# A change to a kernel

A Trainium2 kernel in raw Bass. Each change is traced through the code before it is run; then its result is given, and at the end why.

## The inputs

From the reference program:

~~~python
kernel_name = 'mk_xattn_ffn_d1_seqx_r2_6e580a'
~~~

The reference program's inputs, by name, type and shape:

~~~text
x: float32 [4, 2048, 512]
ctx_1024: float32 [4, 154, 512]
L0_xattn_Wq: float32 [512, 512]
L0_xattn_bq: float32 [512]
L0_xattn_Wk: float32 [512, 512]
L0_xattn_bk: float32 [512]
L0_xattn_Wv: float32 [512, 512]
L0_xattn_bv: float32 [512]
L0_xattn_Wo: float32 [512, 512]
L0_xattn_bo: float32 [512]
L0_ffn_w1: float32 [2048, 512]
L0_ffn_conv_w: float32 [2048, 1, 3]
L0_ffn_conv_b: float32 [2048]
L0_ffn_w2: float32 [512, 2048]
~~~

## The kernel

This version passes the check below. Parts that the changes do not touch are left out, as marked.

~~~python
from contextlib import ExitStack
import concourse.bass as bass
from concourse import mybir
ALU = mybir.AluOpType
ACT = mybir.ActivationFunctionType
AX = mybir.AxisListType
F32 = mybir.dt.float32
F16 = mybir.dt.float16
F8 = mybir.dt.float8e4
P = 128
HALF = 1536.0
ROUND = 1.5 * 2.0 ** 23
WS = 256.0
MASKED = -60000.0
EPS = 1e-5
QMAX = 127.0
def build(nc, x, ctx_in, Wq, bq, Wk, bk, Wv, bv, Wo, bo, w1, conv_w, conv_b, w2, out):
    NBATCH, L, D = x.shape
    S = ctx_in.shape[1]
    CH = w1.shape[0]
    HD = 32
    NG = D // P
    J = P // HD
    H = NG * J
    KT = D // P
    CT = CH // P
    TB = 512
    TT = TB // P
    BPB = L // TB
    NB = NBATCH * BPB
    S0, S1 = P, S - P
    SK = NBATCH * S
    SA = S0 + HD
    PAIR = 2 * S
    CG = CT // 4
    NS = NG * (J + 1)
# ... lines 37 to 39 left out
    kh_d = nc.dram_tensor("kh_scratch", (P, NG, SK), F16).ap()
    kl_d = nc.dram_tensor("kl_scratch", (P, NG, SK), F16).ap()
    v_d = nc.dram_tensor("v_scratch", (SK, D), F32).ap()
    def at(t, per, k):
        return t * per + k
    with ExitStack() as ctx:
        def sb(name, shape, dt):
            return ctx.enter_context(nc.sbuf_tensor(name, shape, dt))
        def sem(name):
            return ctx.enter_context(nc.semaphore(name))
# ... lines 50 to 107 left out
        ps = ctx.enter_context(nc.psum_tensor("ps", [P, 8, 512], F32))
        A = [ps[:, i, :] for i in range(6)]
        F = [ps[:, 6 + i, :] for i in range(2)]
        TURN = [A[0], A[1], A[4], A[5]]
        SPREAD = [A[5], A[4], F[0], F[1]]
        def halves(bank, n):
            return bank.bitcast(F16)[:, 0:n]
        def xq_half(k):
            return A[4 + k // 2].bitcast(F16)[:, (k % 2) * TB:(k % 2 + 1) * TB]
        def hq(c):
            return h[:, c, :].bitcast(F16)[:, 0:2 * TB:2]
        def hlq(i):
            return osb[:, i, :].bitcast(F16)[:, 0:2 * D:2]
        def ah(k):
            return pexp[:].rearrange("p a t -> p (a t)").bitcast(F16)[:, k * TB:(k + 1) * TB]
        def al(k):
            return osb[:, k, :].bitcast(F16)[:, 0:2 * TB:2]
        stage = h[:].rearrange("p c t -> p (c t)")
        wnat = stage[:, 0:4 * KT * D].rearrange("p (w i k) -> p w i k", w=4, i=KT)
        w1nat = stage.rearrange("p (c k) -> p c k", k=D)
        w2nat = stage.rearrange("p (i c) -> p i c", c=CH)
        w1tern = stage.bitcast(F16)[:, 0:2 * CT * D:2].rearrange("p (c k) -> p c k", k=D)
        w2tern = stage.bitcast(F16)[:, 0:2 * CT * D:2].rearrange("p (i c) -> p i c", c=CH)
# ... lines 131 to 140 left out
        V_AT = (0, 1, 2, 3, 0)
# ... lines 142 to 157 left out
        w_sum = sem("w_sum")
        w_nat = sem("w_nat")
        w_tp = sem("w_tp")
        w_out = sem("w_out")
        w_cs = sem("w_cs")
# ... lines 163 to 185 left out
        rb_ok = sem("rb_ok")
        at_ok = sem("at_ok")
        ah_ok = sem("ah_ok")
        al_ok = sem("al_ok")
        op_ok = sem("op_ok")
        x2_ok = sem("x2_ok")
# ... lines 192 to 220 left out
        CONSTS = 17 + 3 + 2 + J + NG * (2 + J) + 1
        block = ctx.enter_context(nc.Block())
        SILUS = (range(0, 0), range(0, 2), range(2, 5), range(5, 8), range(8, 11), range(11, CT))
        LASTU = 11
        class Share:
            def __init__(self, pool, pool_last):
                self.tiles = {True: pool, False: pool_last}
            def pool(self, s):
                return self.tiles[not isinstance(s, int) or s < NB]
            def dve(self, s):
                return tuple(c for c in range(CT) if c not in self.pool(s))
            def done(self, s, c):
                of_slot = self.pool if c in self.pool(s) else self.dve
                here = of_slot(s).index(c) + 1
                if isinstance(s, int) and s >= NB:
                    return (NB - 2) * len(of_slot(0)) + (s - NB) * len(of_slot(s)) + here
                return at(s, len(of_slot(s)), here - 2 * len(of_slot(s)))
        TAP = Share((0, 1, 2, 3, 4, 5, 6, 8, 9, 10, 11, 12, 13, 14, 15), (0, 1, 2, 4, 5, 6, 8, 9, 10, 12, 14))
        SCALE = Share((0, 2, 4, 5, 7, 8, 10, 12, 13, 15), (2, 5, 8, 11, 14))
        def score_tiles(c):
            n = LASTU + 1
            return range(NS * c // n, NS * (c + 1) // n) if c < n else range(0)
        def slots(eng, slot):
            for s in range(-1, BPB - 1):
                slot(s, s % BPB, s // BPB)
            with eng.Fori(0, NBATCH - 1) as b:
                for j in range(BPB):
                    slot(b * BPB + (BPB - 1 + j), (BPB - 1 + j) % BPB, None, b)
            for s in range(NB - 1, NB + 2):
                slot(s, s % BPB, s // BPB)
        def s_is(s, n):
            return isinstance(s, int) and s == n
        def stages(s):
            if isinstance(s, int):
                return s + 1 < NB, 0 <= s < NB, 2 <= s
            return True, True, True
        @block.sync
        def _(sp):
# ... lines 259 to 266 left out
                sp.dma_start(cw[:], conv_w.rearrange("(c p) o k -> p c (o k)", p=P)).then_inc(small_in, 16)
                sp.dma_start(cb[:], conv_b.rearrange("(c p) -> p c", p=P)).then_inc(small_in, 16)
            sp.wait_ge(bias_ok, 3)
            low = pm[0:1, :, :].rearrange("p a t -> p (a t)").bitcast(F16).rearrange("p (a t) -> p a t", a=4)
            sp.dma_start(brow[1:2, :, :], low[:, 0:2]).then_inc(biaslo_in, 16)
            sp.dma_start(kvrow[1:2, :, :], low[:, 2:4]).then_inc(biaslo_in, 16)
            def load_x(t, ring):
                sp.dma_start(xr[:, ring], xf[bass.ds(t * TB, TB), :].rearrange("(i p) d -> p i d", p=P)
                             ).then_inc(x_in, 16)
            sp.wait_ge(su_tp, 2 * KT)
            load_x(0, 0)
            for k in range(NG):
                sp.wait_ge(su_kvl, 2 * (k + 1))
                kb = khl[:, (k % 2) * 2 * SK:(k % 2 + 1) * 2 * SK]
                sp.dma_start(kh_d[:, k, :], kb[:, 0:SK]).then_inc(k_out[k % 2], 16)
                sp.dma_start(kl_d[:, k, :], kb[:, SK:2 * SK]).then_inc(k_out[k % 2], 16)
                if k == 0:
                    sp.wait_ge(su_tp, 2 * KT + 4 * KT)
                c = slice(k * CG, (k + 1) * CG)
                sp.dma_start(w1nat[:, c], w1.rearrange("(c p) k -> p c k", p=P)[:, c]).then_inc(w_nat, 16)
            sp.wait_ge(su_kvh, 2 * NG + 1)
            for b in range(NBATCH):
                sp.dma_start(v_d[b * S + P:(b + 1) * S, :], vsb[b * HD:b * HD + S1, V_AT[0], :]).then_inc(v_out[0], 16)
            for b in range(NBATCH):
                sp.wait_ge(su_kvh, 2 * NG + 1 + b + 1)
                sp.dma_start(v_d[b * S:b * S + P, :], vsb[:, V_AT[b + 1], :]).then_inc(v_out[1], 16)
            for q in k_out + v_out:
                sp.wait_ge(q, 64)
            sp.wait_ge(const_ok, CONSTS)
            def fetch_kb(b):
                for j in range(J):
                    sp.dma_start(kB[j * HD:(j + 1) * HD, :, j * S:(j + 1) * S],
                                 kh_d[j * HD:(j + 1) * HD, :, bass.ds(b * S, S)]).then_inc(kb_in, 16)
            def fetch_kv(b):
                for j in range(J):
                    for part, src_d in enumerate((kh_d, kh_d, kl_d)):
                        sp.dma_start(kst[part * HD:(part + 1) * HD, j:H:J, 0:S],
                                     src_d[j * HD:(j + 1) * HD, :, bass.ds(b * S, S)]).then_inc(kv_in, 16)
                sp.dma_start(vm[:], v_d[bass.ds(b * S, P), :]).then_inc(kv_in, 16)
                for j in range(J):
                    sp.dma_start(vt[j * HD:j * HD + S1, :, j * HD:(j + 1) * HD],
                                 v_d[bass.ds(b * S + P, S1), :].rearrange("s (g j d) -> s g j d", g=NG, j=J)[:, :, j, :]
                                 ).then_inc(kv_in, 16)
            def slot(s, m, b_static, b=None):
                do_q, do_a, do_f = stages(s)
                nxt = None
                if m == BPB - 1 and do_q:
                    nxt = b + 1 if b is not None else b_static + 1
                if do_q:
                    if not isinstance(s, int) or s >= 3:
                        sp.wait_ge(stored, at(s, 16, -32))
                    if s_is(s, 1):
                        sp.wait_ge(su_kv, 2 * NG + 1 + NBATCH)
                    if not s_is(s, -1):
                        load_x(s + 1, (m + 1) % 4)
                if s_is(s, -1):
                    sp.wait_ge(w_tp, CT)
                    for i in range(KT):
                        sp.dma_start(w2nat[:, i], w2[i * P:(i + 1) * P, :]).then_inc(w_nat, 16)
                if nxt is not None:
                    if b is not None:
                        sp.wait_ge(sq_ok, at(s, 16, 16))
                    fetch_kb(nxt)
                    if b is not None:
                        sp.wait_ge(pv_ok, at(s, NS, NS))
                    fetch_kv(nxt)
                if do_q:
                    sp.wait_ge(qh_ok, at(s, NG, 2 * NG))
                    sp.wait_ge(ql_ok, at(s, NG, 2 * NG))
                    if do_a:
                        sp.wait_ge(s_ok, at(s, NS, NS))
                    for j in range(J):
                        for part, which in enumerate((0, 1, 0)):
                            sp.dma_start(qs[part * HD:(part + 1) * HD, j:H:J, :],
                                         qhl[j * HD:(j + 1) * HD, which, :, :]).then_inc(q_in, 16)
                    sp.wait_ge(mtc, at(s, 1, 2))
                    sp.dma_start(qs[3 * HD:3 * HD + 1, :, :], negmT[:]).then_inc(m_in, 16)
                if do_f:
                    if s_is(s, NB + 1):
                        for i in range(TT):
                            sp.wait_ge(out_ok, at(s, 4, i + 1 - 8))
                            sp.dma_start(of[(s - 2) * TB + i * P:(s - 2) * TB + (i + 1) * P, :],
                                         xr[:, (m + 2) % 4, i, :]).then_inc(stored, 16)
                        return
                    sp.wait_ge(out_ok, at(s, 4, 4 * -1))
                    sp.dma_start(of[bass.ds((s - 2) * TB, TB), :].rearrange("(i p) d -> p i d", p=P),
                                 xr[:, (m + 2) % 4]).then_inc(stored, 16)
            slot(-1, BPB - 1, -1)
            slot(0, 0, 0)
            slot(1, 1, 0)
            slot(2, 2, 0)
            with sp.Fori(0, NBATCH - 1) as b:
                for j in range(BPB):
                    slot(b * BPB + (BPB - 1 + j), (BPB - 1 + j) % BPB, None, b)
            for s in range(NB - 1, NB + 2):
                slot(s, s % BPB, s // BPB)
            sp.wait_ge(stored, 16 * (NB - 1) + 16 * TT)
        @block.gpsimd
        def _(pool):
            gp = nc.gpsimd
            gp.memset(identf[:], 0.0).then_inc(const_ok, 1)
            gp.memset(identh[:], 0.0).then_inc(const_ok, 1)
            gp.memset(onesf[:], 1.0).then_inc(const_ok, 1)
            gp.memset(zmain[:], 0.0).then_inc(const_ok, 1)
            gp.memset(ztail[:], 0.0).then_inc(const_ok, 1)
            gp.memset(sel[:], 0.0).then_inc(const_ok, 1)
            gp.memset(maskq[:], 0.0).then_inc(const_ok, 1)
            gp.memset(maskk[:], 0.0).then_inc(const_ok, 1)
            gp.memset(maskt[:], 0.0).then_inc(const_ok, 1)
            gp.memset(negh[:], -HALF).then_inc(const_ok, 1)
            gp.memset(onesh[:], 1.0).then_inc(const_ok, 1)
            gp.memset(mhalf[:], -0.5).then_inc(const_ok, 1)
            gp.memset(kB[:], 0.0).then_inc(const_ok, 1)
            gp.memset(vt[:], 0.0).then_inc(const_ok, 1)
            gp.memset(kst[:], 0.0).then_inc(const_ok, 1)
            gp.memset(xe[:], 0.0).then_inc(const_ok, 1)
            gp.memset(se[:], 0.0).then_inc(const_ok, 1)
            pool.wait_ge(const_ok, 17)
            written = [17]
            def one_by_one():
                written[0] += 1
                pool.wait_ge(const_ok, written[0])
# ... lines 389 to 417 left out
            def slot(s, m, b_static, b=None):
                do_q, do_a, do_f = stages(s)
                for c in range(CT):
                    if do_q and c == 5:
                        pool.wait_ge(ln1, at(s, 7, 10))
                        gp.tensor_tensor(nw1[:, 1, :], nw1[:, 0, :], mhalf[:], ALU.pow).then_inc(pw1, 1)
                    if do_f and c in TAP.pool(s):
                        pool.wait_ge(c1_ok, at(s, CT, c + 1 - 2 * CT))
                        right = g[:, c % 4, 2:TB + 2]
# ... lines 427 to 429 left out
                if do_a:
                    for k in range(NG):
                        pool.wait_ge(ah_ok, at(s, NG, k + 1))
                        gp.tensor_tensor(al(k), osb[:, k, :], ah(k), ALU.subtract).then_inc(al_ok, 1)
                if do_f:
                    pool.wait_ge(r2c, at(s, 1, -1))
                    for c in SCALE.pool(s):
# ... lines 437 to 442 left out
        def _(pe):
            mm, tp = nc.tensor.matmul, nc.tensor.transpose
            pe.wait_ge(const_ok, CONSTS)
            def split_products(bank, terms, **kw):
                n = len(terms)
                for i, (a, b_) in enumerate(terms):
                    r = mm(bank, a, b_, start=i == 0, stop=i == n - 1, **kw)
                return r
            n = 0
            def bank_free(n):
                if n >= 4:
                    pe.wait_ge(su_hi, n - 3)
                    pe.wait_ge(su_lo, n - 3)
# ... lines 456 to 473 left out
            def w_sums(w):
                pe.wait_ge(w_step, 9 * w + 2)
                mm(F[w][:, 0:1], onesf[:], mw[:, w, 0:1], start=True, stop=True).then_inc(w_sum, 1)
            def w_turn(w, c):
                if c == 0:
                    pe.wait_ge(w_step, 9 * w + 8)
                if w or c >= 2:
                    pe.wait_ge(w_out, w * CT + c - 1)
                bank = halves(F[c % 2], 512)
                for k in range(KT):
                    src_ = w1tern[:, c, k * P:(k + 1) * P] if w == 0 else w2tern[:, k, c * P:(c + 1) * P]
                    r = tp(bank[:, k * P:(k + 1) * P], src_, identh[:])
                r.then_inc(w_tp, 1)
            def w_colsums(w):
                pe.wait_ge(w_out, (w + 1) * CT)
                if w == 0:
                    for c in range(CT):
                        for k in range(KT):
                            r = mm(F[0][:, c:c + 1], w1T[:, k, c * P:(c + 1) * P], negh[:, 0:1], start=k == 0, stop=k == KT - 1)
                else:
                    for c in range(CT):
                        r = mm(F[0][0:1, :], onesh[:, 0:1], w2T[:, c, :], start=c == 0, stop=c == CT - 1)
                r.then_inc(w_cs, 1)
# ... lines 497 to 511 left out
            for b_ in range(-1, NBATCH):
                if n >= 2 * NG + 2:
                    pe.wait_ge(su_kvh, n - 1)
                else:
                    pe.wait_ge(su_kvl, n - 1)
                for bb in range(NBATCH) if b_ < 0 else (b_,):
                    lo_, hi_ = (bb * S + P, (bb + 1) * S) if b_ < 0 else (bb * S, bb * S + P)
                    at_ = bb * HD if b_ < 0 else 0
                    kw = dict(tile_position=(0, at_)) if b_ < 0 else {}
                    terms = [(ctxT[:, c, i, lo_:hi_], WvT[:, a, i, :])
                             for i in range(KT) for a, c in ((0, 0), (0, 1), (1, 0))]
# ... lines 523 to 529 left out
            def slot(s, m, b_static, b=None):
                do_q, do_a, do_f = stages(s)
                ffn_before = not isinstance(s, int) or s >= 3
                batch = None
                if do_a and m == 0:
                    batch = b + 1 if b is not None else b_static
                def score(i):
                    gi, j = divmod(i, J + 1)
                    bank = A[i % 3]
                    if i < 3:
                        if i == 0:
# ... lines 541 to 545 left out
                            if batch is not None:
                                pe.wait_ge(kv_in, at(batch, 272, 272))
                    else:
                        pe.wait_ge(e_ok, at(s, NS, i - 2))
                    first = m == 0
                    if j < J:
                        hh = gi * J + j
                        r = mm(bank, kst[:, hh, 0:P], qs[0:3 * HD + 1, hh, :], start=True, stop=True)
                        if first:
                            r = mm(bank[:, 0:S], identh[:], maskk[:], start=False, stop=True, skip_group_check=True)
                    else:
                        for q in range(J):
                            hh = gi * J + q
# ... lines 559 to 563 left out
                def pv(i):
# ... lines 565 to 571 left out
                    if j < J:
# ... lines 573 to 575 left out
                        r = mm(z[rows, :], zmain[:, gi, :], pr, start=gi == 0, stop=False,
                               tile_position=(0, j * HD), skip_group_check=True)
                    else:
                        mm(o, vt[:, gi, :], pr, start=False, stop=True, skip_group_check=True)
                        r = mm(z, ztail[:, gi, :], pr, start=False, stop=gi == NG - 1, skip_group_check=True)
                    r.then_inc(pv_ok, 1)
                def carry(bank):
                    mm(bank[:, 0:2], negh[:], onesh[:, 0:2], start=True, stop=True)
                def mm1_halo():
                    if ffn_before:
                        pe.wait_ge(out_ok, at(s, 4, 4 - 12))
                    pe.wait_ge(edge, at(s, 5, 2 - 10))
                    carry(F[0])
                    for c in range(CT):
                        for k in range(KT):
                            r = mm(F[0][:, 2 * c:2 * c + 2], w1T[:, k, c * P:(c + 1) * P], xe[:, k, :],
                                   start=k == 0, stop=k == KT - 1)
                    r.then_inc(halo_ok, 1)
                def mm1(c):
                    if c == 1:
                        pe.wait_ge(edge, at(s, 5, 4 - 10))
                    elif c >= 2:
                        pe.wait_ge(g_ok, at(s, 2 * CT, 2 * (c - 1) - 4 * CT))
                    elif ffn_before:
                        pe.wait_ge(out_ok, at(s, 4, 3 - 12))
                    if c or ffn_before:
                        carry(F[(c + 1) % 2])
                    for k in range(KT):
                        r = mm(F[(c + 1) % 2], w1T[:, k, c * P:(c + 1) * P], xqT[:, m % 2, k, :], start=k == 0, stop=k == KT - 1)
                    r.then_inc(h1_ok, 1)
                def turn_x(ks):
                    for k in ks:
                        if k == 0:
                            pe.wait_ge(xn_ok, at(s, TT, 2 * TT))
                            if do_a:
                                pe.wait_ge(e_ok, at(s, NS, NS))
                        if k == 3 and do_a:
                            pe.wait_ge(o_ok, at(s, NG, 3))
                        for i in range(TT):
                            r = tp(A[k][:, i * P:(i + 1) * P], xn[:, i, k * P:(k + 1) * P], identf[:])
                        r.then_inc(xt_ok, 1)
                def project_q(k):
                    if k == 0:
                        pe.wait_ge(xth, at(s, KT, 2 * KT))
                        pe.wait_ge(xtl, at(s, KT, 2 * KT))
                    terms = [(WqT[:, a, i, k * P:(k + 1) * P], hl[:, c, i, :])
                             for i in range(KT) for a, c in ((0, 0), (0, 1), (1, 0))]
                    terms.append((brow[:, 0, k * P:(k + 1) * P], onesh[0:2, :]))
                    split_products(A[k], terms).then_inc(q_ok, 1)
                def spread_sums():
                    pe.wait_ge(rz_ok, at(s, 1, 1))
                    pe.wait_ge(o_ok, at(s, NG, NG))
                    for k in range(NG):
                        if k == 2 and do_f:
                            pe.wait_ge(g_ok, at(s, 2 * CT, -2 * CT))
                        if k == 2 and s_is(s, 1):
                            pe.wait_ge(w_step, 18)
                        mm(SPREAD[k], sel[:, k, :], rz[:], start=True, stop=True).then_inc(rb_ok, 1)
                def project_out(i, k):
                    if i == 0 and k == 0:
                        pe.wait_ge(ah_ok, at(s, NG, NG))
                        pe.wait_ge(al_ok, at(s, NG, NG))
                    if i >= 2 and k == 0:
                        pe.wait_ge(x2_ok, at(s, TT, i - 1))
                    bank = A[4 + i % 2]
                    for a, part in ((0, ah), (0, al), (1, ah)):
                        mm(bank, part(k)[:, i * P:(i + 1) * P], WoT[:, a, k, :], start=k == 0 and a == 0 and part is ah, stop=False)
                    if k == KT - 1:
                        mm(bank, onesh[0:2, 0:P], brow[:, 1, :], start=False, stop=True).then_inc(op_ok, 1)
                def query_scores(i, k):
                    mq = (m + 1) % BPB
                    n = i * NG + k
                    if n == 0:
                        if m == BPB - 1:
                            pe.wait_ge(kb_in, at(b + 1 if b is not None else b_static + 1, 64, 64))
                        pe.wait_ge(qh_ok, at(s, NG, 2 * NG))
                        pe.wait_ge(ql_ok, at(s, NG, 2 * NG))
                    if n >= 2:
                        pe.wait_ge(mx_ok, at(s, 16, 16 + n - 1))
                    masked = mq == 0 and i < 2
                    for half in range(2):
                        bank = A[2 * (n % 2) + half][:, 0:PAIR]
                        r = mm(bank, qhl[:, 0, k, i * P:(i + 1) * P], kB[:, k, half * PAIR:(half + 1) * PAIR],
                               start=True, stop=not masked)
                        if masked:
                            r = mm(bank, identh[:], maskq[:, i].rearrange("p a s -> p (a s)"), start=False, stop=True)
                    r.then_inc(sq_ok, 1)
                def turn_maxima():
                    pe.wait_ge(mx_ok, at(s, 16, 32))
                    bank = halves(A[0], TB)
                    for i in range(TT):
                        r = tp(bank[0:H, i * P:(i + 1) * P], negm[:, i, :], identh[:])
                    r.then_inc(mt_ok, 1)
                def turn_xq():
                    for k in range(KT):
                        if k == 0:
                            pe.wait_ge(xq_ok, at(s, TT, TT))
                        bank = xq_half(k)
                        for i in range(TT):
                            r = tp(bank[:, i * P:(i + 1) * P], hlq(i)[:, k * P:(k + 1) * P], identh[:])
                        r.then_inc(xqt_ok, 1)
                def spread_row():
                    if do_q:
                        pe.wait_ge(mx_ok, at(s, 16, 32))
                    pe.wait_ge(dgs_ok, at(s, 1, 1))
                    for i in range(TT):
                        r = mm(A[1][:, i * P:(i + 1) * P], onesf[:], dgs[:, i, :], start=True, stop=True)
                    r.then_inc(sr_ok, 1)
                def turn_pm():
                    pe.wait_ge(pm_ok, at(s, 2, 2 - 4))
                    for i in range(TT):
                        for k in range(2):
                            r = tp(F[i // 2][:, (2 * (i % 2) + k) * P:(2 * (i % 2) + k + 1) * P], pm[:, k, i * P:(i + 1) * P], identf[:])
                    r.then_inc(pmt_ok, 1)
                def spread_scales():
                    pe.wait_ge(fm, at(s, 6, 6 - 12))
                    for i in range(TT):
                        r = mm(F[0][:, i * P:(i + 1) * P], onesf[:], dgr[:, i, :], start=True, stop=True)
                    r.then_inc(r2_ok, 1)
                def mm2(i, tiles=range(CT)):
                    bank = F[(i + 1) % 2]
                    if tiles[0] == 0:
                        if i == 0:
                            pe.wait_ge(hq_ok, at(s, CT, -CT))
                        if i >= 2:
                            pe.wait_ge(out_ok, at(s, 4, i - 1 - 8))
                        mm(bank, negh[0:1, :], csum2[:], start=True, stop=False)
                    for c in tiles:
                        r = mm(bank, hq(c)[:, i * P:(i + 1) * P], w2T[:, c, :], start=False, stop=c == CT - 1)
                    if tiles[-1] == CT - 1:
                        r.then_inc(y_ok, 1)
                for c in range(CT):
                    if do_f and c != LASTU + 2:
                        mm1(c)
                        if c == 0:
                            mm1_halo()
                        if c == LASTU + 1:
                            mm1(c + 1)
                    if do_a:
                        for i in score_tiles(c):
                            score(i)
                            if i >= 2:
                                pv(i - 2)
                    if s_is(s, -1) and c == LASTU + 2:
                        w_sums(0)
                    if s_is(s, 0) and c == 8:
                        pe.wait_ge(w_step, 9)
                        w_sums(1)
                    if s_is(s, 1):
                        w_turn(1, c)
                        if c == CT - 1:
                            w_colsums(1)
                    if do_q and c == LASTU + 1:
                        turn_x(range(KT))
                    if do_a and c == LASTU + 1:
                        for i in range(NS - 2, NS):
                            pv(i)
                for k in range(NG):
                    if do_q:
                        project_q(k)
                    if do_a and k == 1:
                        spread_sums()
                if s_is(s, -1):
                    for k in range(CT):
                        w_turn(0, k)
                    w_colsums(0)
                for i in range(2):
                    if do_a:
                        for k in range(KT):
                            project_out(i, k)
                    if do_f:
                        if i == 0:
                            turn_pm()
                        else:
                            spread_scales()
                for i in range(TT):
                    for k in range(NG):
                        if do_q:
                            query_scores(i, k)
                        if do_a and i < 2:
                            project_out(i + 2, k)
                        if do_f and i == 2:
                            mm2(0, range(CG * k, CG * (k + 1)))
                        if do_f and i == 3 and k == 1:
                            mm2(2)
                    if do_f and i == 2:
                        mm2(1)
                if do_a:
# ... lines 764 to 766 left out
                if do_a:
                    spread_row()
                if do_f:
                    mm2(3)
            slot(-1, BPB - 1, -1)
# ... lines 772 to 780 left out
        def _(act):
            def copy(o, i, **kw):
                return nc.scalar.activation(o, i, ACT.Copy, **kw)
# ... lines 784 to 803 left out
            for b_ in range(-1, NBATCH):
# ... lines 805 to 807 left out
                if b_ == 3:
                    act.wait_ge(v_out[0], 64)
                for rows in (slice(bb * HD, bb * HD + S1) for bb in range(NBATCH)) if b_ < 0 else (slice(0, P),):
                    r = copy(vsb[rows, V_AT[b_ + 1], :], A[2 + n % 2][rows, :], scale=1.0 / WS)
                r.then_inc(su_kvh, 1)
                n += 1
            act.wait_ge(small_in, 32)
            def slot(s, m, b_static, b=None):
                do_q, do_a, do_f = stages(s)
                def exp(i):
                    act.wait_ge(s_ok, at(s, NS, i + 1))
                    if i >= 3:
                        act.wait_ge(pv_ok, at(s, NS, i - 2))
                    nc.scalar.activation(pexp[:, i % 3, :], A[i % 3], ACT.Exp).then_inc(e_ok, 1)
                def o_copy(k):
                    act.wait_ge(pv_ok, at(s, NS, (J + 1) * (k + 1)))
                    if k == 0 and not (isinstance(s, int) and s == 0):
                        act.wait_ge(xqt_ok, at(s, KT, 0))
                    if k == 0 and isinstance(s, int) and s == 0:
                        for q in v_out:
                            act.wait_ge(q, 64)
                    copy(osb[:, k, :], A[3 + 2 * (k % 2)]).then_inc(o_ok, 1)
                def tap0(c):
                    act.wait_ge(g_ok, at(s, 2 * CT, 2 * (c + 1) - 4 * CT))
                    if c == 0:
                        if isinstance(s, int) and s == 2:
                            act.wait_ge(w_tp, 2 * CT)
                        else:
                            act.wait_ge(y_ok, at(s, TT, -2 * TT))
                    nc.scalar.activation(h[:, c, :], g[:, c % 4, 0:TB], ACT.Identity, bias=cb[:, c:c + 1],
                                         scale=cw[:, c, 0:1]).then_inc(c0_ok, 1)
                def silu(c):
                    act.wait_ge(c2p_ok if c in TAP.pool(s) else c2_ok, TAP.done(s, c))
                    nc.scalar.activation(h[:, c, :], h[:, c, :], ACT.Silu).then_inc(si_ok, 1)
                def r2_copy():
                    act.wait_ge(r2_ok, at(s, 1, -1))
                    copy(r2[:], F[0]).then_inc(r2c, 1)
                def rounded(c):
                    act.wait_ge(u_ok if c in SCALE.pool(s) else v_ok, SCALE.done(s, c))
                    copy(hq(c), h[:, c, :], bias=HALF).then_inc(hq_ok, 1)
                def normalise1():
                    act.wait_ge(ln1, at(s, 7, 14))
                    if do_a:
                        act.wait_ge(xt_ok, at(s, KT, KT))
                    else:
                        for q in k_out:
                            act.wait_ge(q, 64)
                    for i in range(TT):
                        nc.scalar.activation(xn[:, i, :], xr[:, (m + 1) % 4, i, :], ACT.Identity, bias=nb1[:, i:i + 1],
                                             scale=nw1[:, 2, i:i + 1]).then_inc(xn_ok, 1)
                def x_high(k):
                    act.wait_ge(xt_ok, at(s, KT, KT + k + 1))
                    if k == 0 and do_a:
                        act.wait_ge(q_ok, at(s, NG, NG))
                    copy(hl[:, 0, k, :], A[k]).then_inc(xth, 1)
                def q_high(k):
                    act.wait_ge(q_ok, at(s, NG, NG + k + 1))
                    if k == 0 and do_a:
                        act.wait_ge(q_in, at(s, 192, 192))
                    copy(qhl[:, 0, k, :], A[k], scale=1.0 / WS).then_inc(qh_ok, 1)
                def at_high(k):
                    act.wait_ge(at_ok, at(s, NG, k + 1))
                    copy(ah(k), osb[:, k, :]).then_inc(ah_ok, 1)
                for c in range(CT + 1):
                    if do_a:
                        for i in score_tiles(c):
                            exp(i)
                            if i % (J + 1) == 3 and i > J:
                                o_copy(i // (J + 1) - 1)
                    if do_f and c >= 1:
                        tap0(c - 1)
                    if do_q and c == 9:
                        normalise1()
                    if do_q and c == LASTU + 1:
                        for k in range(KT):
                            x_high(k)
                    if do_a and c == LASTU + 1:
                        o_copy(NG - 1)
                    if do_f and do_a and c > LASTU:
                        for k in SILUS[c - LASTU - 1]:
                            silu(k)
                    if do_f and not do_a and c >= 4:
                        silu(c - 4)
                if do_f:
                    for k in SILUS[CT - LASTU] if do_a else range(CT - 3, CT):
                        silu(k)
                if do_a:
                    for k in range(NG):
                        at_high(k)
                if do_q:
                    for k in range(NG):
                        q_high(k)
                if do_f:
                    r2_copy()
                    for c in range(CT):
                        rounded(c)
                if do_a:
                    act.wait_ge(ln2, at(s, 11, 11))
                    for i in range(TT):
                        nc.scalar.activation(hlq(i), osb[:, i, :], ACT.Copy, bias=HALF, scale=qm1[:, 3, i:i + 1]).then_inc(xq_ok, 1)
                    for k in range(KT):
                        act.wait_ge(xqt_ok, at(s, KT, k + 2 - k % 2))
                        copy(xqT[:, m % 2, k, :], xq_half(k)).then_inc(xqc, 1)
                if do_q:
                    act.wait_ge(mt_ok, at(s, 1, 2))
                    if do_a:
                        act.wait_ge(m_in, at(s, 16, 16))
                    copy(negmT[:], halves(A[0], TB)[0:H, :]).then_inc(mtc, 1)
                if do_a:
                    act.wait_ge(sr_ok, at(s, 1, 1))
                    copy(srow[:, m % 2, :], A[1]).then_inc(src, 1)
            slots(act, slot)
        @block.vector
        def _(dve):
            ve = nc.vector
            dve.wait_ge(const_ok, CONSTS)
            dve.wait_ge(brow_in, 64)
            bl = pm[0:1, :, :].rearrange("p a t -> p (a t)").bitcast(F16).rearrange("p (a t) -> p a t", a=4)
            ve.tensor_scalar(osb[0:1, :, :], osb[0:1, :, :], WS, None, ALU.mult).then_inc(bias_ok, 1)
            dve.wait_ge(bias_ok, 1)
            for a, row in ((0, brow), (2, kvrow)):
                r = ve.tensor_copy(row[0:1, :, :], osb[0:1, a:a + 2, :])
            r.then_inc(bias_ok, 1)
            dve.wait_ge(bias_ok, 2)
            for a, row in ((0, brow), (2, kvrow)):
                r = ve.tensor_tensor(bl[:, a:a + 2], osb[0:1, a:a + 2, :], row[0:1, :, :], ALU.subtract)
            r.then_inc(bias_ok, 1)
            n = 0
            for k in range(KT):
                for half in range(2):
                    dve.wait_ge(su_hi, n + 1)
                    o = slice(half * PAIR, (half + 1) * PAIR)
                    ve.tensor_tensor(ctxT[:, 1, k, o], TURN[n % 4][:, 0:PAIR], ctxT[:, 0, k, o], ALU.subtract).then_inc(su_lo, 1)
                    n += 1
            for WT in (WkT, WvT, WqT, WoT):
                for k in range(KT):
                    dve.wait_ge(su_hi, n + 1)
                    ve.scalar_tensor_tensor(out=WT[:, 1, k, :], in0=TURN[n % 4][:, :], scalar=WS, in1=WT[:, 0, k, :],
                                            op0=ALU.mult, op1=ALU.subtract).then_inc(su_lo, 1)
                    n += 1
            n = 0
            for k in range(NG):
                for half in range(2):
                    dve.wait_ge(su_kvh, n + 1)
                    o = (k % 2) * 2 * SK + half * PAIR
# ... lines 953 to 956 left out
            def w_mean(w):
                dve.wait_ge(w_nat, 64 * (w + 1))
                ve.tensor_reduce(gh[:, :, 0], stage.rearrange("p (c k) -> p c k", k=D), AX.X, ALU.add,
                                 apply_absolute_value=True).then_inc(w_step, 1)
                dve.wait_ge(w_step, 9 * w + 1)
                ve.tensor_reduce(mw[:, w, 0:1], gh[:, :, 0], AX.X, ALU.add).then_inc(w_step, 1)
            def w_quant(w):
                tern = w1tern if w == 0 else w2tern
                nat = w1nat if w == 0 else w2nat
                k0 = 9 * w
                dve.wait_ge(w_sum, w + 1)
                ve.tensor_scalar(mw[:, w, 1:2], F[w][:, 0:1], 1.0 / (CH * D), EPS, ALU.mult, ALU.max).then_inc(w_step, 1)
                dve.wait_ge(w_step, k0 + 3)
                ve.reciprocal(mw[:, w, 2:3], mw[:, w, 1:2]).then_inc(w_step, 1)
# ... lines 971 to 973 left out
                dve.wait_ge(w_step, k0 + 6)
                ve.tensor_scalar(nat, nat, -1.0, ROUND, ALU.max, ALU.add).then_inc(w_step, 1)
                dve.wait_ge(w_step, k0 + 7)
                ve.tensor_scalar(tern, nat, ROUND, None, ALU.subtract).then_inc(w_step, 1)
            def w_copy(w, c):
                dve.wait_ge(w_tp, w * CT + c + 1)
                src_ = halves(F[c % 2], 512)
                if w == 0:
                    o = w1T[:, :, c * P:(c + 1) * P]
                    src_ = src_.rearrange("p (k n) -> p k n", k=KT)
                else:
                    o = w2T[:, c, :]
                ve.tensor_copy(o, src_, saturate=False).then_inc(w_out, 1)
            def w_bias(w):
                dve.wait_ge(w_cs, w + 1)
                if w == 0:
                    ve.tensor_copy(bias1[:], F[0][:, 0:CT]).then_inc(w_step, 1)
                else:
                    ve.tensor_copy(csum2[:], F[0][0:1, :]).then_inc(w_step, 1)
            def rsqrt(sem_, s_off, per, base, nw):
                ve.tensor_tensor(nw[:, 2, :], nw[:, 1, :], nw[:, 1, :], ALU.mult).then_inc(sem_, 1)
                dve.wait_ge(sem_, at(s_off, per, base + 1))
                ve.scalar_tensor_tensor(out=nw[:, 3, :], in0=nw[:, 2, :], scalar=-0.5, in1=nw[:, 0, :],
                                        op0=ALU.mult, op1=ALU.mult).then_inc(sem_, 1)
                dve.wait_ge(sem_, at(s_off, per, base + 2))
                ve.scalar_tensor_tensor(out=nw[:, 2, :], in0=nw[:, 3, :], scalar=1.5, in1=nw[:, 1, :],
                                        op0=ALU.add, op1=ALU.mult).then_inc(sem_, 1)
                dve.wait_ge(sem_, at(s_off, per, base + 3))
            def slot(s, m, b_static, b=None):
                do_q, do_a, do_f = stages(s)
                mf = m % 2
                mt = (m + 2) % BPB
                def norm1_part(i):
                    if i == 0:
                        dve.wait_ge(x_in, at(s, 16, 32))
                    r = ve.bn_stats(st1[:, i, :], xr[:, (m + 1) % 4, i, :])
                    if i == TT - 1:
                        r.then_inc(ln1, 1)
                def norm1_stats():
                    dve.wait_ge(ln1, at(s, 7, 8))
                    ve.memset(tick[:], 0.0)
                    for i in range(TT):
                        r = ve.bn_aggr(mv1[:, i, :], st1[:, i, :])
                    r.then_inc(ln1, 1)
                    dve.wait_ge(ln1, at(s, 7, 9))
                    ve.tensor_scalar(nw1[:, 0, :], mv1[:, :, 1], EPS, None, ALU.add).then_inc(ln1, 1)
                def norm1():
                    dve.wait_ge(pw1, at(s, 1, 2))
                    rsqrt(ln1, s, 7, 10, nw1)
                    if do_a:
                        dve.wait_ge(xn_ok, at(s, TT, TT))
                    ve.scalar_tensor_tensor(out=nb1[:], in0=mv1[:, :, 0], scalar=-1.0, in1=nw1[:, 2, :],
                                            op0=ALU.mult, op1=ALU.mult).then_inc(ln1, 1)
                def edges():
                    last = mt == BPB - 1
                    r_ = (m + 1) % 2
                    if last:
                        ve.memset(se[:, 1:2], 0.0).then_inc(edge, 1)
                        ve.memset(xe[:, :, 1:2], 0.0).then_inc(edge, 1)
                    else:
                        dve.wait_ge(src, at(s, 1, 0))
                        ve.tensor_copy(se[:, 1:2], srow[:, r_, 0:1]).then_inc(edge, 1)
                        ve.tensor_copy(xe[:, :, 1:2], xqT[:, r_, :, 0:1]).then_inc(edge, 1)
                def halo():
# ... lines 1038 to 1043 left out
                    if mt == BPB - 1:
                        ve.tensor_copy(xe[:, :, 0:1], xqT[:, mf, :, TB - 1:TB])
                        ve.memset(se[:, 0:1], 0.0).then_inc(edge, 1)
                    else:
                        ve.tensor_copy(xe[:, :, 0:1], xqT[:, mf, :, TB - 1:TB])
                        ve.tensor_copy(se[:, 0:1], srow[:, mf, TB - 1:TB]).then_inc(edge, 1)
                def dequant(c):
                    dve.wait_ge(h1_ok, at(s, CT, c + 1 - 2 * CT))
                    if c >= 4:
                        dve.wait_ge(c2p_ok if c - 4 in TAP.pool(s) else c2_ok, TAP.done(s, c - 4))
                    ve.scalar_tensor_tensor(out=g[:, c % 4, 1:TB + 1], in0=F[(c + 1) % 2], scalar=bias1[:, c:c + 1],
                                            in1=srow[:, mf, :], op0=ALU.add, op1=ALU.mult).then_inc(g_ok, 1)
                    if c == 0:
                        halo()
                    ve.tensor_copy(g[:, c % 4, 0:TB + 2:TB + 1], gh[:, c, :]).then_inc(g_ok, 1)
                def taps(c):
                    dve.wait_ge(c0_ok, at(s, CT, c + 1 - 2 * CT))
                    ve.scalar_tensor_tensor(out=h[:, c, :], in0=g[:, c % 4, 1:TB + 1], scalar=cw[:, c, 1:2],
                                            in1=h[:, c, :], op0=ALU.mult, op1=ALU.add).then_inc(c1_ok, 1)
                    if c in TAP.dve(s):
                        dve.wait_ge(c1_ok, at(s, CT, c + 1 - 2 * CT))
                        ve.scalar_tensor_tensor(out=h[:, c, :], in0=g[:, c % 4, 2:TB + 2], scalar=cw[:, c, 2:3],
                                                in1=h[:, c, :], op0=ALU.mult, op1=ALU.add).then_inc(c2_ok, 1)
                def absmax(k):
                    dve.wait_ge(si_ok, at(s, CT, 8 * (k + 1) - 2 * CT))
                    if k == 0 and not (isinstance(s, int) and s == 2):
                        dve.wait_ge(r2_ok, at(s, 1, -2))
                    ve.tensor_reduce(pm[:, k, :], h[:, 8 * k:8 * k + 8, :].rearrange("p c t -> p t c"), AX.X, ALU.max,
                                     apply_absolute_value=True).then_inc(pm_ok, 1)
                def scales2():
                    dve.wait_ge(pmt_ok, at(s, 1, -1))
                    ve.tensor_reduce(qm2[:, 0, :], ps[:, 6:8, :].rearrange("p b (i n) -> p (b i) n", n=2 * P),
                                     AX.X, ALU.max).then_inc(fm, 1)
                    dve.wait_ge(fm, at(s, 6, 1 - 12))
                    ve.tensor_scalar(qm2[:, 1, :], qm2[:, 0, :], EPS, None, ALU.max).then_inc(fm, 1)
                    dve.wait_ge(fm, at(s, 6, 2 - 12))
                    ve.reciprocal(qm2[:, 2, :], qm2[:, 1, :]).then_inc(fm, 1)
# ... lines 1081 to 1087 left out
                def x_low(k):
                    dve.wait_ge(xth, at(s, KT, KT + k + 1))
                    ve.tensor_tensor(hl[:, 1, k, :], A[k], hl[:, 0, k, :], ALU.subtract).then_inc(xtl, 1)
                def q_low(k):
                    dve.wait_ge(qh_ok, at(s, NG, NG + k + 1))
                    ve.scalar_tensor_tensor(out=qhl[:, 1, k, :], in0=A[k], scalar=1.0 / WS, in1=qhl[:, 0, k, :],
                                            op0=ALU.mult, op1=ALU.subtract).then_inc(ql_ok, 1)
                def reciprocal():
                    dve.wait_ge(pv_ok, at(s, NS, NS))
                    if not (isinstance(s, int) and s == 0):
                        dve.wait_ge(rb_ok, at(s, NG, 0))
                    ve.reciprocal(rz[:], A[4]).then_inc(rz_ok, 1)
                def attention(k):
                    dve.wait_ge(rb_ok, at(s, NG, k + 1))
                    ve.tensor_tensor(osb[:, k, :], osb[:, k, :], SPREAD[k], ALU.mult).then_inc(at_ok, 1)
                def residual(i):
                    dve.wait_ge(op_ok, at(s, TT, i + 1))
                    ve.scalar_tensor_tensor(out=xr[:, m, i, :], in0=A[4 + i % 2], scalar=1.0 / WS, in1=xr[:, m, i, :],
                                            op0=ALU.mult, op1=ALU.add).then_inc(x2_ok, 1)
                    dve.wait_ge(x2_ok, at(s, TT, i + 1))
                    r = ve.bn_stats(st2[:, i, :], xr[:, m, i, :])
                    if i == TT - 1:
                        r.then_inc(ln2, 1)
                def maximum(i, k):
                    n = i * NG + k
                    dve.wait_ge(sq_ok, at(s, 16, 16 + n + 1))
                    if n == 0 and do_a:
                        dve.wait_ge(mt_ok, at(s, 1, 1))
                    banks = ps[:, 2 * (n % 2):2 * (n % 2) + 2, 0:PAIR].rearrange("p b (e s) -> p b e s", s=S)
                    ve.tensor_reduce(negm[:, i, k * J:(k + 1) * J].rearrange("p (b e) -> p b e", b=2), banks,
                                     AX.X, ALU.max, negate=True).then_inc(mx_ok, 1)
                def scaled(c):
                    dve.wait_ge(r2c, at(s, 1, -1))
                    ve.tensor_tensor(h[:, c, :], h[:, c, :], r2[:], ALU.mult).then_inc(v_ok, 1)
                def norm2():
                    dve.wait_ge(ln2, at(s, 11, 1))
                    ve.memset(tick[:], 0.0)
                    for i in range(TT):
                        r = ve.bn_aggr(mv2[:, i, :], st2[:, i, :])
                    r.then_inc(ln2, 1)
                    dve.wait_ge(ln2, at(s, 11, 2))
                    ve.tensor_scalar(nw2[:, 0, :], mv2[:, :, 1], EPS, None, ALU.add).then_inc(ln2, 1)
                def quantise():
# ... lines 1131 to 1136 left out
                    r.then_inc(ln2, 1)
                    if do_f:
                        result(0)
                    dve.wait_ge(ln2, at(s, 11, 7))
                    ve.tensor_reduce(qm1[:, 0, :], osb[:], AX.X, ALU.max, apply_absolute_value=True).then_inc(ln2, 1)
                    dve.wait_ge(ln2, at(s, 11, 8))
                    ve.tensor_scalar(qm1[:, 1, :], qm1[:, 0, :], EPS, None, ALU.max).then_inc(ln2, 1)
                    dve.wait_ge(ln2, at(s, 11, 9))
                    ve.reciprocal(qm1[:, 2, :], qm1[:, 1, :])
# ... lines 1146 to 1154 left out
                def result(i):
                    dve.wait_ge(y_ok, at(s, TT, i + 1 - 2 * TT))
                    ve.scalar_tensor_tensor(out=xr[:, (m + 2) % 4, i, :], in0=F[(i + 1) % 2], scalar=s2[:, i:i + 1],
                                            in1=xr[:, (m + 2) % 4, i, :], op0=ALU.mult, op1=ALU.add).then_inc(out_ok, 1)
                if do_f:
                    edges()
                for c in range(CT + 2):
                    if s_is(s, -1) and c == 9:
                        w_mean(0)
                    if s_is(s, -1) and c == 15:
                        w_quant(0)
                        for k in range(CT):
                            w_copy(0, k)
                        w_bias(0)
                    if s_is(s, 0) and c == 0:
                        w_mean(1)
                    if s_is(s, 0) and c == 9:
                        w_quant(1)
                    if s_is(s, 1) and 2 <= c:
                        w_copy(1, c - 2)
                        if c == CT + 1:
                            w_bias(1)
                    if do_f:
                        if c < CT:
                            dequant(c)
# ... lines 1180 to 1192 left out
                if do_a:
                    for k in range(NG):
                        attention(k)
                if do_f:
                    absmax(0)
                    absmax(1)
                if do_q:
                    q_low(0)
                    q_low(1)
                if do_f:
                    scales2()
                if do_q:
                    q_low(2)
                    q_low(3)
                if do_a:
                    residual(0)
                    residual(1)
                if do_f and not do_a:
                    for c in SCALE.dve(s):
                        scaled(c)
                for i in range(TT):
                    if i == 3:
                        if do_a:
                            quantise()
                        elif do_f:
                            result(0)
                        if do_f:
                            result(1)
                    for k in range(NG):
                        if do_q:
                            maximum(i, k)
                        if do_f and do_a and i < 2 and k < 3:
                            scaled(SCALE.dve(s)[3 * i + k])
                    if do_a and i < 2:
                        residual(i + 2)
                        if i == 1:
                            norm2()
                if do_f:
                    result(2)
                    result(3)
# ... lines 1233 to 1241 left out
_INS = ["x", "ctx_1024", "L0_xattn_Wq", "L0_xattn_bq", "L0_xattn_Wk", "L0_xattn_bk", "L0_xattn_Wv", "L0_xattn_bv",
        "L0_xattn_Wo", "L0_xattn_bo", "L0_ffn_w1", "L0_ffn_conv_w", "L0_ffn_conv_b", "L0_ffn_w2"]
def kernel(**inputs):
# ... lines 1245 to 1249 left out
    for name in _INS:
        a = np.ascontiguousarray(inputs[name])
        arrays[f"in_{name}"] = a
        args.append(nc.dram_tensor(f"in_{name}", a.shape, mybir.dt.from_np(a.dtype), kind="ExternalInput").ap())
    out = nc.dram_tensor("out", inputs["x"].shape, F32, kind="ExternalOutput").ap()
# ... lines 1255 to 1258 left out
~~~

## The check

Each version is built for the chip and then run in the instruction-level simulator with its race detector on. The run must end, and the outputs must be finite and agree with the reference within bounds. A version can fail by a data race, a semaphore race, a deadlock, NaN or inf, wrong values, a read of memory that it has not written, or a refusal by the build. The simulator fills memory that was never written with NaN and refuses most reads of bytes that still belong to an earlier tile. The race detector takes semaphore waits and drains, with what follows from them, as order. Queue order serves between TensorE's matmuls and transposes, except in the row-tile case below; on another engine it does not order a compute instruction's write after an earlier compute instruction's read, whatever the distance. It also counts as data races, when nothing orders them, two engines on one PSUM bank and 32-partition quadrant, reads included; two matmuls from different row tiles of one tiling mode into one bank and quadrant; and two Pool instructions in which different Q7 cores both read or both write the same 16 partitions, the cores being counted from each operand's start partition. A wait on an engine's compute instruction covers its earlier compute instructions. Most reads of SBUF or PSUM bytes last written under another tensor's name are refused, padding included.

## Change 1, to the kernel above

~~~diff
--- before.py
+++ after.py
@@ -319,10 +319,6 @@
                         sp.wait_ge(su_kv, 2 * NG + 1 + NBATCH)
                     if not s_is(s, -1):
                         load_x(s + 1, (m + 1) % 4)
-                if s_is(s, -1):
-                    sp.wait_ge(w_tp, CT)
-                    for i in range(KT):
-                        sp.dma_start(w2nat[:, i], w2[i * P:(i + 1) * P, :]).then_inc(w_nat, 16)
                 if nxt is not None:
                     if b is not None:
                         sp.wait_ge(sq_ok, at(s, 16, 16))
@@ -330,6 +326,10 @@
                     if b is not None:
                         sp.wait_ge(pv_ok, at(s, NS, NS))
                     fetch_kv(nxt)
+                if s_is(s, -1):
+                    sp.wait_ge(w_tp, CT)
+                    for i in range(KT):
+                        sp.dma_start(w2nat[:, i], w2[i * P:(i + 1) * P, :]).then_inc(w_nat, 16)
                 if do_q:
                     sp.wait_ge(qh_ok, at(s, NG, 2 * NG))
                     sp.wait_ge(ql_ok, at(s, NG, 2 * NG))
@@ -632,9 +632,8 @@
                             pe.wait_ge(w_step, 18)
                         mm(SPREAD[k], sel[:, k, :], rz[:], start=True, stop=True).then_inc(rb_ok, 1)
                 def project_out(i, k):
-                    if i == 0 and k == 0:
-                        pe.wait_ge(ah_ok, at(s, NG, NG))
-                        pe.wait_ge(al_ok, at(s, NG, NG))
+                    if i == 0:
+                        pe.wait_ge(al_ok, at(s, NG, k + 1))
                     if i >= 2 and k == 0:
                         pe.wait_ge(x2_ok, at(s, TT, i - 1))
                     bank = A[4 + i % 2]
~~~

### Trace

1. Diff, in order.
 - Hunk 1a: removes from the `sync` slot the `w_tp` wait and the four `w2nat` loads (buffer `h` through `stage`, semaphore `w_nat`) that stood before the `nxt` block.
 - Hunk 1b: puts the same lines after `fetch_kb`/`fetch_kv` (kB, kst, vm, vt; `kb_in`, `kv_in`).
 - Hunk 2: in `project_out`, for `i == 0`, replaces the two k=0 waits (`ah_ok` and `al_ok` at NG) by a per-k wait `al_ok >= s*NG + k + 1`. This concerns ah (pexp), al (osb), and banks A[4] and A[5].

2. Hunk 1, slot s=-1: m = BPB-1, b is None and b_static = -1, so nxt = 0. Neither `sq_ok` nor `pv_ok` is waited on, and fetch_kb(0) and fetch_kv(0) now start before `w_tp >= CT`. Could they read scratch too early? The lines `for q in k_out + v_out: sp.wait_ge(q, 64)` come first, so kh_d, kl_d and v_d have landed. Could they collide with the memsets of kB, vt and kst? `sp.wait_ge(const_ok, CONSTS)` also comes first. The first printed reader of kB is query_scores(0,0) behind `kb_in >= 64`; kst is read behind `kv_in >= 272` (12+1+4 = 17 DMAs, 17*16 = 272). The allocations are left out, but each tensor is a separate name.

3. Does the later w2 load upset anything? It still follows `w_tp >= CT`, which the PE's w_turn(0, CT-1) gives after project_q in slot -1, with no dependence on sync's later work. w_mean(1) waits `w_nat >= 128` = 8 DMAs of 16, still the same eight. The fetches hold no wait in this slot, so no cycle is formed. The other slots never satisfy `s_is(s, -1)`. This hunk is sound on the printed lines.

4. Hunk 2, operands. NG = KT = 4 by the four-entry SPREAD, A and xq_half uses. At s=0 the waits are al_ok >= 1, 2, 3, 4 for k = 0..3; at s=5 they are 21..24. Is ah(k) covered now that `ah_ok` is gone? Pool runs `pool.wait_ge(ah_ok, at(s, NG, k + 1))` before the subtract that increments `al_ok`, so al_ok = s*4+k+1 implies that ACT's copy into ah(k) completed. Both operands of `part(k)` are ready for their own k. For i=1..3 the PE has already passed al_ok = s*4+4. The data operands are fine.

5. What else did the old wait at k=0 cover? The output bank: `bank = A[4 + i % 2]`, so project_out(0,0) writes A[4] with start. Who used A[4] last? `SPREAD = [A[5], A[4], F[0], F[1]]`: spread_sums writes A[4] for k=1, and DVE reads it in attention(1), `ve.tensor_tensor(osb[:, k, :], osb[:, k, :], SPREAD[k], ALU.mult).then_inc(at_ok, 1)`.

6. Is attention(1) ordered before that matmul? Take s=0. The PE waits al_ok >= 1. Pool's first subtract follows ah_ok >= 1; ACT's at_high(0) follows `at_ok >= 1`; at_ok = 1 is attention(0), which reads A[5]. The chain stops there. attention(1) gives at_ok = 2, hence ah_ok 2 and al_ok 2, which the PE first demands at k=1, after the three k=0 matmuls have been issued to A[4].

7. Does another PE wait close it? After spread_sums come project_q(2) and project_q(3), which wait on nothing since their waits sit under `k == 0`; slot 0 has do_f False, so nothing else intervenes. spread_sums itself waits on rz_ok and o_ok, which precede the attention multiplies. At a middle slot the same sequence holds, with al_ok >= 4s+1; at s = NB-1, without do_q, spread_sums is missing no wait that would help. DVE queue order puts attention(0) before attention(1), which is the wrong direction. Thus the write of A[4] and the read of A[4] by DVE are unordered.

8. Remaining banks: project_out(1, k) writes A[5], read by attention(0), which al_ok >= 1 covers. turn_pm writes F[0] and F[1] after al_ok = 4s+4, so attention(2) and attention(3) are done. residual(0) and x2_ok for i >= 2 are unchanged.

9. Weighing: the load move closes through `k_out`, `v_out` and `const_ok`. The per-k wait loses the cover for A[4]. By timing, attention(1) may often finish while ACT and Pool work on k=0, so values could come out right; but between two engines the detector takes only semaphore waits and drains, with what follows from them, as order, and the Trainium skill's PSUM page says engines must be kept apart by bank and quadrant. The expected failure is a data race at slot 0, PE write against VectorE read on bank A[4].

Verdict before the run: it fails with a data race (chance of passing: 4 in 100).

### Result

The version failed with a data race.

~~~text
PsumBankConflict: PSUM bank conflict (core 0): PE WRITE(ps) and the earlier DVE READ(ps) both use PSUM bank 4, partitions 0-31, and nothing orders them: the earlier instruction is DVE instruction #129 and engine PE is only synchronized with DVE instructions through #128.
Prior Instruction I-10276 : DVE TensorTensor wait:S[rb_ok]>=2 out=[dt.float32@osb_set+512:[[2048, 128], [1, 512]]] in=[dt.float32@osb_set+512:[[2048, 128], [1, 512]], dt.float32@ps_set+2048:[[4096, 128], [1, 512]]] op=AluOpType.mult  update:S[at_ok]++1
Current Instruction I-2438 :  PE Matmult wait:S[al_ok]>=1 out=[dt.float32@ps_set+2048:[[4096, 128], [1, 512]]] in=[dt.float16@WoT_set:[[4096, 128], [1, 512]], dt.float16@pexp_set:[[3072, 128], [1, 128]]] start_tensor_calc=True stop_tensor_calc=False tile_size=(128, 128) tile_position=(0, 0) 
~~~

## Trying a fix

Step 6 found this: DVE instruction #129 is attention(1), waiting `rb_ok` >= 2 and reading PSUM bank 4; #128 is attention(0), all that the Matmult's `al_ok` >= 1 covers. The first write of A[4] needs attention(1)'s `at_ok` increment; later k inherit that order.

~~~diff
--- before.py
+++ after.py
@@ -634,4 +634,6 @@
                 def project_out(i, k):
                     if i == 0:
+                        if k == 0:
+                            pe.wait_ge(at_ok, at(s, NG, 2))
                         pe.wait_ge(al_ok, at(s, NG, k + 1))
                     if i >= 2 and k == 0:
~~~

`at_ok` >= 4s+2 puts attention(1)'s read of A[4] before the first matmul there, and the per-k `al_ok` waits stay. A[5] is covered by `al_ok` >= 4s+1, F[0] and F[1] by 4s+4. The count matches at_high's, and attention(1) needs only `rb_ok` >= 4s+2, already issued by the PE, so no cycle forms. Later `at_ok` increments follow the counted ones on DVE. The remaining risk is an unseen user of these buffers in left-out lines. Chance of passing: 93 in 100.

The patched version passed the check.

The run confirms that one `at_ok` wait before the first k=0 matmul orders A[4]; the patched version was not run on a chip. This cures the fault and keeps the per-k `al_ok` waits. It gives up only the overlap of the k=0 matmuls with `attention(1)`. The forecast's "needs only `rb_ok` >= 4s+2" leaves out the DVE queue: `attention(1)` also stands behind `attention(0)`. The moved loads passed together with this patch, and no run tested them alone.

## Why change 1 failed

The rule, in the check and in the Trainium skill's PSUM page, is that two engines on one bank and quadrant must be ordered, whatever operands are ready. Before the change, the k=0 waits at NG covered all four multiplies. A chip would be exposed too: an overlap raises `PSUM_COLLISION`, and an early write would replace sums not yet read. Whether the timing overlaps there is not run.

The trace in hindsight. The trace's forecast was right. Steps 5 and 6 decided it and hold: the shared bank, then a count that stops one multiply short. The message confirms the bank, the engines and the directions of the accesses. The patched version keeps the moved loads of steps 2 and 3, so the check accepts them there. Step 2 rested in part on left-out allocations, as it said. Step 8's clearance of A[5] for i=1 holds: the multiply that reads it is the one already covered.

To carry over. When one wait for a full count is split into per-tile waits, list what the full count also released, above all the PSUM bank about to be written, and check that the smaller count, or another wait, still covers that bank's last reader.
